# Preparation phase reordered on all four compute engines, with the arctanh chain split in two

A Trainium2 kernel in raw Bass, reviewed for correctness before it was run.

## The reference

~~~python
import numpy as np
import jax
import jax.numpy as jnp
def _softmax(x, axis=-1):
    return jax.nn.softmax(x, axis=axis)
def _gelu(x):
    return jax.nn.gelu(x, approximate=True)
def _silu(x):
    return jax.nn.silu(x)
def _sigmoid(x):
    return jax.nn.sigmoid(x)
def _layernorm(x, axis=-1, eps=1e-05):
    m = jnp.mean(x, axis=axis, keepdims=True)
    v = jnp.var(x, axis=axis, keepdims=True)
    return (x - m) / jnp.sqrt(v + eps)
def _scatter_add(tgt, idx, src, axis=0):
    return tgt.at[idx].add(src)
def _segment_sum(src, seg, n):
    return jax.ops.segment_sum(src, seg, n)
kernel_name = 'mk_adaln_ffn_d1_seqx_r8_ff8b64'
def setup_inputs(seed: int=0):
    np.random.seed(seed)
    _w = jnp.asarray
    def _rec_inputs():
        import jax
        import jax.numpy as jnp
        _rk = jax.random.key(seed)
        x = -7.109e-05 + 0.9999 * jax.random.normal(jax.random.fold_in(_rk, 1), (32, 32, 256), jnp.float32)
        _lenS = 32 - jax.random.randint(jax.random.fold_in(_rk, 7), (32,), 0, max(1, 32 // 4) + 1, jnp.int32)
        _lenS2 = 32 - jax.random.randint(jax.random.fold_in(_rk, 8), (32,), 0, max(1, 32 // 4) + 1, jnp.int32)
        itok_B_1_198 = jax.random.randint(jax.random.fold_in(_rk, 11), (32,), 1, 199, jnp.int32)
        return (x, itok_B_1_198)
    x, itok_B_1_198 = _rec_inputs()
    def _L0_cond_setup():
        import jax, jax.numpy as jnp
        import numpy as np
        B, C, T = (128, 32, 256)
        S, D = (200, 32)
        key = jax.random.key(seed)
        k1, k2, k3 = jax.random.split(key, 3)
        x = jax.random.normal(k1, (B, C, T), dtype=jnp.float32)
        conditions = jax.random.randint(k2, (B,), 0, S, dtype=jnp.int64)
        weights = jax.random.normal(k3, (S, C, D), dtype=jnp.float32) / jnp.sqrt(jnp.float32(C))
        return {'x': x, 'conditions': conditions, 'weights': weights}
    _L0_cond_all = _L0_cond_setup()
    _L0_cond_in = {k: v for k, v in _L0_cond_all.items() if k in ('weights',)}
    del _L0_cond_all
    def _L0_ffn_setup():
        import jax, jax.numpy as jnp
        import numpy as np
        EPS = 1e-08
        def _rmsnorm(x, g):
            return g * (x * jax.lax.rsqrt(jnp.mean(x * x, axis=-1, keepdims=True) + EPS))
        def _act_quant(x):
            scale = 127.0 / jnp.clip(jnp.max(jnp.abs(x), axis=-1, keepdims=True), 0.0001, None)
            y = jnp.clip(jnp.round(x * scale), -128, 127) / scale
            return x + jax.lax.stop_gradient(y - x)
        def _ternary_quant(w):
            s = jnp.mean(jnp.abs(w))
            wq = jnp.round(jnp.tanh(w / (s + EPS))) * jnp.arctanh(s)
            return w + jax.lax.stop_gradient(wq - w)
        def _linear_bit(x, w, g):
            xq = _act_quant(_rmsnorm(x, g))
            wq = _ternary_quant(w)
            return jnp.einsum('bsd,od->bso', xq, wq)
        key = jax.random.key(seed)
        k = jax.random.split(key, 4)
        B, S, D, H = (4, 256, 256, 1024)
        std_up = float(np.sqrt(2.0 / (D + H)))
        std_dn = float(np.sqrt(2.0 / (H + D)))
        return {'x': jax.random.normal(k[0], (B, S, D), dtype=jnp.float32), 'w1': jax.random.normal(k[1], (H, D), dtype=jnp.float32) * std_up, 'g1': jnp.ones((D,), dtype=jnp.float32), 'w2': jax.random.normal(k[2], (H, D), dtype=jnp.float32) * std_up, 'g2': jnp.ones((D,), dtype=jnp.float32), 'w3': jax.random.normal(k[3], (D, H), dtype=jnp.float32) * std_dn, 'g3': jnp.ones((H,), dtype=jnp.float32)}
    _L0_ffn_all = _L0_ffn_setup()
    _L0_ffn_in = {k: v for k, v in _L0_ffn_all.items() if k in ('w1', 'g1', 'w2', 'g2', 'w3', 'g3')}
    del _L0_ffn_all
    return {'x': x, 'itok_B_1_198': itok_B_1_198, 'L0_cond_weights': _L0_cond_in['weights'], 'L0_ffn_w1': _L0_ffn_in['w1'], 'L0_ffn_g1': _L0_ffn_in['g1'], 'L0_ffn_w2': _L0_ffn_in['w2'], 'L0_ffn_g2': _L0_ffn_in['g2'], 'L0_ffn_w3': _L0_ffn_in['w3'], 'L0_ffn_g3': _L0_ffn_in['g3']}
def reference(x, itok_B_1_198, L0_cond_weights, L0_ffn_w1, L0_ffn_g1, L0_ffn_w2, L0_ffn_g2, L0_ffn_w3, L0_ffn_g3):
    import jax
    import jax.numpy as jnp
    def _L0_cond_ref(x, conditions, weights):
        import jax, jax.numpy as jnp
        import numpy as np
        B, C, T = (128, 32, 256)
        S, D = (200, 32)
        w = weights[conditions]
        return jnp.einsum('bct,bcd->bdt', x, w)
    def _L0_ffn_ref(x, w1, g1, w2, g2, w3, g3):
        import jax, jax.numpy as jnp
        import numpy as np
        EPS = 1e-08
        def _rmsnorm(x, g):
            return g * (x * jax.lax.rsqrt(jnp.mean(x * x, axis=-1, keepdims=True) + EPS))
        def _act_quant(x):
            scale = 127.0 / jnp.clip(jnp.max(jnp.abs(x), axis=-1, keepdims=True), 0.0001, None)
            y = jnp.clip(jnp.round(x * scale), -128, 127) / scale
            return x + jax.lax.stop_gradient(y - x)
        def _ternary_quant(w):
            s = jnp.mean(jnp.abs(w))
            wq = jnp.round(jnp.tanh(w / (s + EPS))) * jnp.arctanh(s)
            return w + jax.lax.stop_gradient(wq - w)
        def _linear_bit(x, w, g):
            xq = _act_quant(_rmsnorm(x, g))
            wq = _ternary_quant(w)
            return jnp.einsum('bsd,od->bso', xq, wq)
        swish = jax.nn.silu(_linear_bit(x, w1, g1))
        x_v = _linear_bit(x, w2, g2)
        h = swish * x_v
        return _linear_bit(h, w3, g3)
    x = x + _L0_ffn_ref(_L0_cond_ref(x, itok_B_1_198, L0_cond_weights), L0_ffn_w1, L0_ffn_g1, L0_ffn_w2, L0_ffn_g2, L0_ffn_w3, L0_ffn_g3)
    return x
_drawn_inputs = setup_inputs
def setup_inputs(seed=0):
    import zlib
    import numpy as np
    out = dict(_drawn_inputs(seed))
    spreads = {'L0_ffn_g1': (1.0, 0.2), 'L0_ffn_g2': (1.0, 0.2), 'L0_ffn_g3': (1.0, 0.2)}
    factors = {}
    for name, (base, spread) in spreads.items():
        noise = np.random.default_rng([zlib.crc32(name.encode()), seed]).standard_normal(out[name].shape)
        drawn = base * np.exp(spread * noise) if base else spread * noise
        out[name] = jnp.asarray(drawn.astype(out[name].dtype))
    for name, factor in factors.items():
        out[name] = (out[name] * factor).astype(out[name].dtype)
    return out
~~~

## The kernel before

This version passed the check below.

~~~python
import concourse.bass as bass
from concourse import mybir
from contextlib import ExitStack
FP32 = mybir.dt.float32
BF16 = mybir.dt.bfloat16
FP16 = mybir.dt.float16
INT32 = mybir.dt.int32
UINT32 = mybir.dt.uint32
ALU = mybir.AluOpType
ACT = mybir.ActivationFunctionType
AX = mybir.AxisListType
P = 128
BATCH, CHAN, FEAT = 32, 32, 256
HID = 1024
TOKENS = BATCH * CHAN
TILES = TOKENS // P
PAIRS = TILES // 2
PER_TILE = P // CHAN
KD = FEAT // P
KH = HID // P
HALF = HID // 2
EPS = 1e-8
QMAX = 127.0
FLOOR = 1e-4
FLOOR_STEP = FLOOR / QMAX
OFFSET = 1536.0
ROUNDER = float(2 ** 23 + 0x6600)
def adaln_ffn(nc, x, cond, cond_w, w1, g1, w2, g2, w3, g3, out):
    ctx = ExitStack()
    with ctx:
        def sb(name, shape, dt=FP32):
            return ctx.enter_context(nc.sbuf_tensor(name, shape, dt))
        def sem(name):
            return ctx.enter_context(nc.semaphore(name))
        def low_half(ap):
            return ap.bitcast(FP16).rearrange("p (n two) -> p n two", two=2)[:, :, 0]
        x_sb = sb("x_sb", [P, TILES, FEAT])
        w_sb = [sb("w1_sb", [P, KH, FEAT]), sb("w2_sb", [P, KH, FEAT]), sb("w3_sb", [P, KD, HID])]
        cond_i = sb("cond_i", [PER_TILE, TILES], INT32)
        ident = sb("ident", [P, P], FP16)
        ones = sb("ones", [P, P])
        group32 = sb("group32", [PER_TILE, P])
        part_i = sb("part_i", [P, 1], INT32)
        chan_i = sb("chan_i", [P, 1], INT32)
        rounder = sb("rounder", [P, 1])
        neg_offset = sb("neg_offset", [P, 1])
        minus_one = sb("minus_one", [P, 3])
        roots = sb("roots", [P, 2, 2])
        cond_f = sb("cond_f", [PER_TILE, TILES])
        row_idx = sb("row_idx", [P, TILES], INT32)
        cw_rows = sb("cw_rows", [P, TILES, CHAN])
        cw_diag = sb("cw_diag", [P, TILES, P])
        g12 = sb("g12", [P, 2, FEAT])
        g3_all = sb("g3_all", [P, HID])
        abs_junk = sb("abs_junk", [P, 6, HID], BF16)
        abs_sum = sb("abs_sum", [P, 6])
        mean_abs = sb("mean_abs", [P, 3])
        inv_mean = sb("inv_mean", [P, 3])
        eps_mean = sb("eps_mean", [P, 3])
        w_t = [sb("w1_t", [P, KD, HID], BF16), sb("w2_t", [P, KD, HID], BF16), sb("w3_t", [P, KH, FEAT], BF16)]
        lg = sb("lg", [P, 10, 3])
        log_u = sb("log_u", [P, 3])
        atanh = sb("atanh", [P, 3])
        x_sq_junk = sb("x_sq_junk", [P, TILES, FEAT], BF16)
        h_sq_junk = sb("h_sq_junk", [P, 2, HID], BF16)
        xg = sb("xg", [P, 2, 2, 2, FEAT])
        xr = sb("xr", [P, 2, 2, 2, FEAT])
        x_ss = sb("x_ss", [P, PAIRS, 2])
        x_base = sb("x_base", [P, PAIRS, 2, 2])
        x_root = sb("x_root", [P, PAIRS, 2, 2])
        x_peak = sb("x_peak", [P, PAIRS, 2, 2])
        x_step = sb("x_step", [P, PAIRS, 2, 2])
        x_scale = sb("x_scale", [P, PAIRS, 2, 2])
        x_deq0 = sb("x_deq0", [P, PAIRS, 2, 2])
        x_deq = sb("x_deq", [P, 2, PAIRS, 2])
        xq_t = sb("xq_t", [P, 2, KD, TOKENS], BF16)
        gate = sb("gate", [P, 2, HID])
        hid = sb("hid", [P, 2, HID])
        hg = sb("hg", [P, 2, HID])
        hr = sb("hr", [P, 2, HID])
        hq_t = sb("hq_t", [P, 2, KH, P], BF16)
        h_ss = sb("h_ss", [P, 2])
        h_base = sb("h_base", [P, 2, 2])
        h_root = sb("h_root", [P, 2, 2])
        h_peak = sb("h_peak", [P, 2])
        h_step = sb("h_step", [P, 2])
        h_scale = sb("h_scale", [P, 2])
        h_deq0 = sb("h_deq0", [P, 2])
        h_deq = sb("h_deq", [P, 2])
        a_ps = ctx.enter_context(nc.psum_tensor("a_ps", [P, HID], FP32))
        v_ps = ctx.enter_context(nc.psum_tensor("v_ps", [P, HID], FP32))
        t_ps = [ctx.enter_context(nc.psum_tensor(f"t_ps{i}", [P, HID], FP16)) for i in range(2)]
        y_ps = [ctx.enter_context(nc.psum_tensor(f"y_ps{i}", [P, HALF], FP32)) for i in range(2)]
        xc_ps = [a_ps[:, i * HALF:(i + 1) * HALF].rearrange("p (t f) -> p t f", t=2) for i in range(2)]
        xt_ps = [v_ps[:, i * HALF:(i + 1) * HALF].bitcast(FP16) for i in range(2)]
        idx_ps = y_ps[1][:, 0:TILES]
        tot_ps = [y_ps[1][:, 16:17], y_ps[0][:, 16:17], y_ps[1][:, 18:19]]
        cond_in, g12_in, g3_in = sem("cond_in"), sem("g12_in"), sem("g3_in")
        w_in = [[sem(f"w{m + 1}_in{h}") for h in range(2)] for m in range(3)]
        x_in = [sem(f"x_in{p}") for p in range(PAIRS)]
        cw_in = [sem(f"cw_in{p}") for p in range(PAIRS)]
        stored = sem("stored")
        group_made, part_made, ones_made, ident_made = sem("group_made"), sem("part_made"), sem("ones_made"), sem("ident_made")
        xr_a, wq_a, neg_made = sem("xr_a"), sem("wq_a"), sem("neg_made")
        rounder_made, roots_made, diag_zero = sem("rounder_made"), sem("roots_made"), sem("diag_zero")
        cond_cast, chan_made, idx_summed, idx_ready = sem("cond_cast"), sem("chan_made"), sem("idx_summed"), sem("idx_ready")
        diag_ready = sem("diag_ready")
        abs_a, abs_v, tot_ready, mean_ready, inv_ready = sem("abs_a"), sem("abs_v"), sem("tot_ready"), sem("mean_ready"), sem("inv_ready")
        tanh_done, w_rounded, wt_ready, wq_ready = sem("tanh_done"), sem("w_rounded"), sem("wt_ready"), sem("wq_ready")
        lg_step, log_in, log_done, atanh_ready = sem("lg_step"), sem("log_in"), sem("log_done"), sem("atanh_ready")
        mean_step = sem("mean_step")
        xc_ready, xss_ready, xg_ready, xpeak_ready = sem("xc_ready"), sem("xss_ready"), sem("xg_ready"), sem("xpeak_ready")
        xbase_ready, xroot_ready, xstep_ready, xscale_ready = sem("xbase_ready"), sem("xroot_ready"), sem("xstep_ready"), sem("xscale_ready")
        xr_ready, xt_ready, xq_ready, xdeq0_ready, xdeq_ready = sem("xr_ready"), sem("xt_ready"), sem("xq_ready"), sem("xdeq0_ready"), sem("xdeq_ready")
        a_ready, v_ready, gate_ready, hid_ready = sem("a_ready"), sem("v_ready"), sem("gate_ready"), sem("hid_ready")
        hg_last = sem("hg_last")
        hss_ready, hg_ready, hbase_ready, hroot_ready = sem("hss_ready"), sem("hg_ready"), sem("hbase_ready"), sem("hroot_ready")
        hpeak_ready, hstep_ready, hscale_ready, hdeq0_ready, hdeq_ready = sem("hpeak_ready"), sem("hstep_ready"), sem("hscale_ready"), sem("hdeq0_ready"), sem("hdeq_ready")
        hr_ready, ht_ready, hq_ready, y_ready, out_ready = sem("hr_ready"), sem("ht_ready"), sem("hq_ready"), sem("y_ready"), sem("out_ready")
        block = ctx.enter_context(nc.Block())
        x_rows = x.rearrange("b c f -> (b c) f").rearrange("(t p) f -> p t f", p=P)
        out_rows = out.rearrange("b c f -> (b c) f").rearrange("(t p) f -> p t f", p=P)
        cond_rows = cond_w.rearrange("s c d -> (s c) d")
        w_rows = [w1.rearrange("(j p) d -> p j d", p=P), w2.rearrange("(j p) d -> p j d", p=P),
                  w3.rearrange("(c p) h -> p c h", p=P)]
        n_weights = HID * FEAT
        @block.sync
        def _(sp):
            def load_w(m, h):
                n = w_sb[m].shape[1] // 2
                sp.dma_start(w_sb[m][:, h * n:(h + 1) * n, :], w_rows[m][:, h * n:(h + 1) * n, :]).then_inc(w_in[m][h], 16)
            def load_x(p):
                sp.dma_start(x_sb[:, 2 * p:2 * p + 2, :], x_rows[:, 2 * p:2 * p + 2, :]).then_inc(x_in[p], 16)
            sp.dma_start(cond_i[:], cond.rearrange("(t b) -> b t", b=PER_TILE), allow_slow_non_contiguous=True).then_inc(cond_in, 16)
            load_w(0, 0)
            load_w(0, 1)
            load_w(1, 0)
            sp.wait_ge(w_in[0][0], 16)
            load_w(1, 1)
            sp.wait_ge(w_in[0][1], 16)
            load_x(0)
            sp.wait_ge(w_in[1][0], 16)
            for k, g in enumerate((g1, g2)):
                sp.dma_start(g12[:, k, :], g.partition_broadcast(P)).then_inc(g12_in, 16)
            sp.wait_ge(w_in[1][1], 16)
            load_x(1)
            sp.wait_ge(x_in[0], 16)
            load_w(2, 0)
            sp.wait_ge(x_in[1], 16)
            load_w(2, 1)
            sp.wait_ge(w_in[2][0], 16)
            load_x(2)
            sp.wait_ge(w_in[2][1], 16)
            load_x(3)
            sp.wait_ge(x_in[2], 16)
            sp.dma_start(g3_all[:], g3.partition_broadcast(P)).then_inc(g3_in, 16)
            for t in range(TILES):
                sp.wait_ge(out_ready, t + 1)
                sp.dma_start(out_rows[:, t, :], x_sb[:, t, :]).then_inc(stored, 16)
            sp.wait_ge(stored, 16 * TILES)
        @block.gpsimd
        def _(pool):
            pool.memset(group32[:], float(CHAN)).then_inc(group_made, 1)
            pool.wait_ge(group_made, 1)
            pool.affine_select(out=group32[:], in_=group32[:], compare_op=ALU.is_ge, fill=0.0, base=0,
                               pattern=[[1, P]], channel_multiplier=-CHAN).then_inc(group_made, 1)
            pool.wait_ge(group_made, 2)
            pool.affine_select(out=group32[:], in_=group32[:], compare_op=ALU.is_ge, fill=0.0, base=CHAN - 1,
                               pattern=[[-1, P]], channel_multiplier=CHAN).then_inc(group_made, 1)
            pool.iota(part_i[:], [[0, 1]], base=0, channel_multiplier=1).then_inc(part_made, 1)
            pool.memset(ones[:], 1.0).then_inc(ones_made, 1)
            pool.memset(ident[:], 0.0).then_inc(ident_made, 1)
            pool.wait_ge(ident_made, 1)
            pool.affine_select(out=ident[:], in_=ident[:], compare_op=ALU.not_equal, fill=1.0, base=0,
                               pattern=[[-1, P]], channel_multiplier=1).then_inc(ident_made, 1)
            pool.memset(rounder[:], ROUNDER).then_inc(rounder_made, 1)
            pool.memset(neg_offset[:], -OFFSET).then_inc(neg_made, 1)
            pool.memset(roots[:, 0, :], 0.5).then_inc(roots_made, 1)
            pool.memset(roots[:, 1, :], -0.5).then_inc(roots_made, 1)
            pool.memset(minus_one[:], -1.0).then_inc(roots_made, 1)
            pool.memset(cw_diag[:], 0.0).then_inc(diag_zero, 1)
            def gather(t):
                pool.indirect_dma_start(cw_rows[:, t, :], None, cond_rows,
                                        bass.IndirectOffsetOnAxis(ap=row_idx[:, t:t + 1].bitcast(UINT32), axis=0)
                                        ).then_inc(cw_in[t // 2], 16)
            def x_roots(p):
                pool.wait_ge(xss_ready, 2 * (p + 1))
                pool.tensor_scalar(x_base[:, p, 0, :], x_ss[:, p, :], FLOOR_STEP ** 2 / FEAT, FLOOR_STEP ** 2 * EPS,
                                   ALU.mult, ALU.add).then_inc(xbase_ready, 1)
                pool.tensor_scalar(x_base[:, p, 1, :], x_ss[:, p, :], 1.0 / FEAT, EPS,
                                   ALU.mult, ALU.add).then_inc(xbase_ready, 1)
                pool.wait_ge(xbase_ready, 2 * (p + 1))
                pool.tensor_tensor(x_root[:, p], x_base[:, p], roots[:], ALU.pow).then_inc(xroot_ready, 1)
            pool.wait_ge(idx_ready, 1)
            for t in range(TILES):
                gather(t)
            def round_w(m):
                pool.wait_ge(tanh_done, m + 1)
                pool.tensor_scalar(w_sb[m][:], w_sb[m][:], 1.0, ROUNDER, ALU.mult, ALU.add).then_inc(w_rounded, 1)
            def arctanh():
                n = [0]
                def link(ins):
                    ins.then_inc(lg_step, 1)
                    n[0] += 1
                    pool.wait_ge(lg_step, n[0])
                rest, inv_rest, ratio, y, u, u_less, over, inv_u, more, total = (lg[:, i, :] for i in range(10))
                pool.wait_ge(mean_ready, 3)
                link(pool.tensor_scalar(rest, mean_abs[:], -1.0, 1.0, ALU.mult, ALU.add))
                link(pool.tensor_tensor(inv_rest, rest, minus_one[:], ALU.pow))
                link(pool.tensor_tensor(ratio, mean_abs[:], inv_rest, ALU.mult))
                link(pool.tensor_scalar(y, ratio, 2.0, 0.0, ALU.mult, ALU.add))
                link(pool.tensor_scalar(u, ratio, 2.0, 1.0, ALU.mult, ALU.add))
                link(pool.tensor_scalar(u_less, u, 1.0, -1.0, ALU.mult, ALU.add))
                link(pool.tensor_tensor(over, y, u_less, ALU.subtract))
                link(pool.tensor_tensor(inv_u, u, minus_one[:], ALU.pow))
                link(pool.tensor_tensor(more, over, inv_u, ALU.mult))
                pool.wait_ge(log_done, 1)
                link(pool.tensor_tensor(total, log_u[:], more, ALU.add))
                pool.tensor_scalar(atanh[:], total, 0.5, 0.0, ALU.mult, ALU.add).then_inc(atanh_ready, 1)
                pool.wait_ge(atanh_ready, 1)
                pool.wait_ge(xdeq0_ready, PAIRS)
                for k in range(2):
                    pool.tensor_scalar(x_deq[:, k], x_deq0[:, :, k, :], atanh[:, k:k + 1], 1.0, ALU.mult, ALU.mult).then_inc(xdeq_ready, 1)
            pool.wait_ge(roots_made, 3)
            x_roots(0)
            x_roots(1)
            round_w(1)
            x_roots(2)
            x_roots(3)
            round_w(2)
            arctanh()
            def h_roots(t):
                b = t % 2
                pool.wait_ge(hss_ready, t + 1)
                pool.tensor_scalar(h_base[:, b, 0:1], h_ss[:, b:b + 1], FLOOR_STEP ** 2 / HID, FLOOR_STEP ** 2 * EPS,
                                   ALU.mult, ALU.add).then_inc(hbase_ready, 1)
                pool.tensor_scalar(h_base[:, b, 1:2], h_ss[:, b:b + 1], 1.0 / HID, EPS,
                                   ALU.mult, ALU.add).then_inc(hbase_ready, 1)
                pool.wait_ge(hbase_ready, 2 * (t + 1))
                if t >= 2:
                    pool.wait_ge(hdeq0_ready, t - 1)
                pool.tensor_tensor(h_root[:, b], h_base[:, b], roots[:, :, 0], ALU.pow).then_inc(hroot_ready, 1)
            pool.wait_ge(g3_in, 16)
            for t in range(TILES - 1):
                b = t % 2
                pool.wait_ge(hid_ready, t + 1)
                if t >= 2:
                    pool.wait_ge(hr_ready, t - 1)
                pool.tensor_tensor(hg[:, b], hid[:, b], g3_all[:], ALU.mult).then_inc(hg_ready, 1)
                h_roots(t)
            h_roots(TILES - 1)
        @block.scalar
        def _(act):
            nc.scalar.preload_act_table_set("silu_and_others")
            def abs_sum_half(m, h):
                n = w_sb[m].shape[1] // 2
                act.wait_ge(w_in[m][h], 16)
                v = w_sb[m][:, h * n:(h + 1) * n, :]
                act.activation(abs_junk[:, 2 * m + h].rearrange("p (a b) -> p a b", a=n), v, ACT.Abs,
                               accum_out=abs_sum[:, 2 * m + h:2 * m + h + 1]).then_inc(abs_a, 1)
            def tanh(m):
                act.wait_ge(inv_ready, m + 1)
                act.activation(w_sb[m][:], w_sb[m][:], ACT.Tanh, scale=inv_mean[:, m:m + 1]).then_inc(tanh_done, 1)
            def x_squares(p):
                act.wait_ge(xc_ready, p + 1)
                for i in range(2):
                    act.activation(x_sq_junk[:, 2 * p + i], xc_ps[p % 2][:, i, :], ACT.Square,
                                   accum_out=x_ss[:, p, i:i + 1]).then_inc(xss_ready, 1)
            def x_round(p):
                act.wait_ge(xscale_ready, p + 1)
                if p >= 2:
                    act.wait_ge(xt_ready, p - 1)
                for i in range(2):
                    act.activation(xr[:, p % 2, 1, i], xg[:, p % 2, 1, i], ACT.Identity, scale=x_scale[:, p, 1, i:i + 1],
                                   bias=rounder[:]).then_inc(xr_a, 1)
            def keep_w_a(m):
                act.wait_ge(wt_ready, 2 * m + 1)
                act.wait_ge(neg_made, 1)
                act.activation(w_t[m][:, :, 0:HALF], t_ps[0][:, :].rearrange("p (k n) -> p k n", k=KD), ACT.Identity,
                               bias=neg_offset[:]).then_inc(wq_a, 1)
            act.wait_ge(rounder_made, 1)
            abs_sum_half(0, 0)
            abs_sum_half(1, 0)
            tanh(0)
            x_squares(0)
            tanh(1)
            x_squares(1)
            keep_w_a(0)
            x_round(0)
            abs_sum_half(2, 0)
            x_squares(2)
            x_round(1)
            tanh(2)
            x_squares(3)
            keep_w_a(1)
            x_round(2)
            x_round(3)
            act.wait_ge(lg_step, 5)
            act.activation(log_u[:], lg[:, 4, :], ACT.Ln).then_inc(log_done, 1)
            nc.scalar.preload_act_table_set("silu_and_others")
            act.wait_ge(xdeq_ready, 2)
            def silu(t):
                act.wait_ge(a_ready, t + 1)
                if t >= 2:
                    act.wait_ge(hid_ready, t - 1)
                act.activation(gate[:, t % 2], a_ps[:], ACT.Silu,
                               scale=x_deq[:, 0, t // 2, t % 2:t % 2 + 1]).then_inc(gate_ready, 1)
            def squares(t):
                act.wait_ge(hid_ready, t + 1)
                if t >= 2:
                    act.wait_ge(hbase_ready, 2 * (t - 1))
                act.activation(h_sq_junk[:, t % 2], hid[:, t % 2], ACT.Square,
                               accum_out=h_ss[:, t % 2:t % 2 + 1]).then_inc(hss_ready, 1)
            def rounding(t):
                act.wait_ge(hscale_ready, t + 1)
                if t >= 2:
                    act.wait_ge(ht_ready, t - 1)
                act.activation(hr[:, t % 2], hg[:, t % 2], ACT.Identity, scale=h_scale[:, t % 2:t % 2 + 1],
                               bias=rounder[:]).then_inc(hr_ready, 1)
            silu(0)
            for t in range(TILES + 1):
                if t < TILES:
                    squares(t)
                if t + 1 < TILES:
                    silu(t + 1)
                if t >= 1:
                    rounding(t - 1)
        @block.vector
        def _(dve):
            dve.wait_ge(part_made, 1)
            dve.tensor_scalar(chan_i[:], part_i[:], CHAN - 1, None, ALU.bitwise_and).then_inc(chan_made, 1)
            dve.wait_ge(cond_in, 16)
            dve.tensor_copy(cond_f[:], cond_i[:]).then_inc(cond_cast, 1)
            dve.wait_ge(chan_made, 1)
            dve.wait_ge(idx_summed, 1)
            dve.tensor_tensor(row_idx[:], idx_ps, chan_i[:].to_broadcast([P, TILES]), ALU.add).then_inc(idx_ready, 1)
            def abs_sum_half(m):
                n = w_sb[m].shape[1] // 2
                dve.wait_ge(w_in[m][1], 16)
                dve.tensor_reduce(abs_sum[:, 2 * m + 1:2 * m + 2], w_sb[m][:, n:, :], AX.XY, ALU.add,
                                  apply_absolute_value=True).then_inc(abs_v, 1)
            def diagonal(p):
                dve.wait_ge(cw_in[p], 32)
                for b in range(PER_TILE):
                    s = slice(b * CHAN, (b + 1) * CHAN)
                    dve.tensor_copy(cw_diag[s, 2 * p:2 * p + 2, s], cw_rows[s, 2 * p:2 * p + 2, :]).then_inc(diag_ready, 1)
            def mean(m):
                dve.wait_ge(tot_ready, m + 1)
                dve.tensor_scalar(mean_abs[:, m:m + 1], tot_ps[m], 1.0 / n_weights, None, ALU.mult).then_inc(mean_ready, 1)
                dve.wait_ge(mean_ready, m + 1)
                dve.tensor_scalar(eps_mean[:, m:m + 1], mean_abs[:, m:m + 1], EPS, None, ALU.add).then_inc(mean_step, 1)
                dve.wait_ge(mean_step, m + 1)
                dve.reciprocal(inv_mean[:, m:m + 1], eps_mean[:, m:m + 1]).then_inc(inv_ready, 1)
            def round_w(m):
                dve.wait_ge(tanh_done, m + 1)
                dve.tensor_scalar(w_sb[m][:], w_sb[m][:], ROUNDER, None, ALU.add).then_inc(w_rounded, 1)
            def keep_w(m, h):
                dve.wait_ge(wt_ready, 2 * m + h + 1)
                src = t_ps[h][:, :]
                if m < 2:
                    dst, src = w_t[m][:, :, h * HALF:(h + 1) * HALF], src.rearrange("p (k n) -> p k n", k=KD)
                else:
                    dst, src = w_t[m][:, h * 4:(h + 1) * 4, :], src.rearrange("p (j n) -> p j n", j=4)
                dve.tensor_scalar(dst, src, -OFFSET, None, ALU.add).then_inc(wq_ready, 1)
            def x_gains(p):
                dve.wait_ge(xss_ready, 2 * (p + 1))
                if p == 0:
                    dve.wait_ge(g12_in, 32)
                if p >= 2:
                    dve.wait_ge(xr_a, 2 * (p - 1))
                for k in range(2):
                    dve.tensor_tensor(xg[:, p % 2, k], xc_ps[p % 2],
                                      g12[:, k, :].unsqueeze(1).to_broadcast([P, 2, FEAT]), ALU.mult).then_inc(xg_ready, 1)
            def x_peak_of(p):
                dve.wait_ge(xg_ready, 2 * (p + 1))
                dve.tensor_reduce(x_peak[:, p], xg[:, p % 2], AX.X, ALU.max,
                                  apply_absolute_value=True).then_inc(xpeak_ready, 1)
            def x_scales(p):
                dve.wait_ge(xpeak_ready, p + 1)
                dve.wait_ge(xroot_ready, p + 1)
                dve.scalar_tensor_tensor(x_step[:, p], x_peak[:, p], 1.0 / QMAX,
                                         x_root[:, p, 0, :].unsqueeze(1).to_broadcast([P, 2, 2]), ALU.mult, ALU.max
                                         ).then_inc(xstep_ready, 1)
                dve.wait_ge(xstep_ready, p + 1)
                dve.reciprocal(x_scale[:, p], x_step[:, p]).then_inc(xscale_ready, 1)
                dve.tensor_tensor(x_deq0[:, p], x_step[:, p],
                                  x_root[:, p, 1, :].unsqueeze(1).to_broadcast([P, 2, 2]), ALU.mult).then_inc(xdeq0_ready, 1)
                dve.wait_ge(xscale_ready, p + 1)
                if p >= 2:
                    dve.wait_ge(xt_ready, p - 1)
                for i in range(2):
                    dve.tensor_scalar(xr[:, p % 2, 0, i], xg[:, p % 2, 0, i], x_scale[:, p, 0, i:i + 1], ROUNDER,
                                      ALU.mult, ALU.add).then_inc(xr_ready, 1)
            def x_keep(p):
                dve.wait_ge(xt_ready, p + 1)
                dve.tensor_scalar(xq_t[:, :, :, 2 * P * p:2 * P * (p + 1)].rearrange("p k c n -> p (k c) n"),
                                  xt_ps[p % 2].rearrange("p (s n) -> p s n", s=2 * KD), -OFFSET, None,
                                  ALU.add).then_inc(xq_ready, 1)
            abs_sum_half(0)
            abs_sum_half(1)
            mean(0)
            dve.wait_ge(diag_zero, 1)
            diagonal(0)
            mean(1)
            round_w(0)
            diagonal(1)
            x_gains(0)
            x_peak_of(0)
            keep_w(0, 1)
            x_scales(0)
            x_gains(1)
            x_peak_of(1)
            abs_sum_half(2)
            x_scales(1)
            x_keep(0)
            diagonal(2)
            x_gains(2)
            x_peak_of(2)
            mean(2)
            x_scales(2)
            x_keep(1)
            diagonal(3)
            x_gains(3)
            x_peak_of(3)
            keep_w(1, 1)
            x_scales(3)
            x_keep(2)
            x_keep(3)
            keep_w(2, 0)
            keep_w(2, 1)
            dve.wait_ge(xdeq_ready, 2)
            def hidden(t):
                dve.wait_ge(gate_ready, t + 1)
                dve.wait_ge(v_ready, t + 1)
                if t >= 2:
                    dve.wait_ge(hss_ready, t - 1)
                    dve.wait_ge(hg_ready, t - 1)
                dve.scalar_tensor_tensor(hid[:, t % 2], v_ps[:], x_deq[:, 1, t // 2, t % 2:t % 2 + 1], gate[:, t % 2],
                                         ALU.mult, ALU.mult).then_inc(hid_ready, 1)
            def peak_of(t):
                b = slice(t % 2, t % 2 + 1)
                if t < TILES - 1:
                    dve.wait_ge(hg_ready, t + 1)
                else:
                    dve.wait_ge(hg_last, 1)
                dve.tensor_reduce(h_peak[:, b], hg[:, t % 2], AX.X, ALU.max, apply_absolute_value=True).then_inc(hpeak_ready, 1)
            def step_of(t):
                b = slice(t % 2, t % 2 + 1)
                dve.wait_ge(hpeak_ready, t + 1)
                dve.wait_ge(hroot_ready, t + 1)
                dve.tensor_scalar(h_step[:, b], h_peak[:, b], 1.0 / QMAX, h_root[:, t % 2, 0:1],
                                  ALU.mult, ALU.max).then_inc(hstep_ready, 1)
            def scale_of(t):
                b = slice(t % 2, t % 2 + 1)
                dve.wait_ge(hstep_ready, t + 1)
                if t >= 2:
                    dve.wait_ge(hr_ready, t - 1)
                dve.reciprocal(h_scale[:, b], h_step[:, b]).then_inc(hscale_ready, 1)
                dve.tensor_scalar(h_deq0[:, b], h_step[:, b], h_root[:, t % 2, 1:2], atanh[:, 2:3],
                                  ALU.mult, ALU.mult).then_inc(hdeq0_ready, 1)
            def keep_h(t):
                dve.wait_ge(ht_ready, t + 1)
                if t >= 2:
                    dve.wait_ge(y_ready, t - 1)
                dve.tensor_scalar(hq_t[:, t % 2], t_ps[t % 2][:, :].rearrange("p (j n) -> p j n", j=KH), -OFFSET, None,
                                  ALU.add).then_inc(hq_ready, 1)
            def residual(t):
                dve.wait_ge(y_ready, t + 1)
                dve.wait_ge(hdeq0_ready, t + 1)
                dve.scalar_tensor_tensor(x_sb[:, t], y_ps[t % 2][:, 0:FEAT], h_deq0[:, t % 2:t % 2 + 1], x_sb[:, t],
                                         ALU.mult, ALU.add).then_inc(out_ready, 1)
            for t in range(TILES + 3):
                if t < TILES:
                    hidden(t)
                if t == TILES - 1:
                    dve.wait_ge(hid_ready, TILES)
                    dve.wait_ge(hr_ready, TILES - 2)
                    dve.wait_ge(g3_in, 16)
                    dve.tensor_tensor(hg[:, t % 2], hid[:, t % 2], g3_all[:], ALU.mult).then_inc(hg_last, 1)
                if 0 <= t - 1 < TILES:
                    peak_of(t - 1)
                if 0 <= t - 3:
                    residual(t - 3)
                if 0 <= t - 1 < TILES:
                    step_of(t - 1)
                if 0 <= t - 2 < TILES:
                    keep_h(t - 2)
                if 0 <= t - 1 < TILES:
                    scale_of(t - 1)
        @block.tensor
        def _(pe):
            pe.wait_ge(group_made, 3)
            pe.wait_ge(cond_cast, 1)
            pe.matmul(idx_ps, group32[:], cond_f[:], start=True, stop=True).then_inc(idx_summed, 1)
            def condition(p):
                pe.wait_ge(diag_ready, PER_TILE * (p + 1))
                pe.wait_ge(x_in[p], 16)
                if p >= 2:
                    pe.wait_ge(xg_ready, 2 * (p - 1))
                for i in range(2):
                    last = pe.matmul(xc_ps[p % 2][:, i, :], cw_diag[:, 2 * p + i, :], x_sb[:, 2 * p + i, :],
                                     start=True, stop=True)
                last.then_inc(xc_ready, 1)
            def total(m):
                if m == 0:
                    pe.wait_ge(idx_ready, 1)
                    pe.wait_ge(ones_made, 1)
                elif m == 2:
                    pe.wait_ge(mean_ready, 1)
                pe.wait_ge(abs_a, m + 1)
                pe.wait_ge(abs_v, m + 1)
                for h in range(2):
                    last = pe.matmul(tot_ps[m], ones[:], abs_sum[:, 2 * m + h:2 * m + h + 1], start=(h == 0), stop=(h == 1))
                last.then_inc(tot_ready, 1)
            def x_turn(p):
                pe.wait_ge(xr_ready, 2 * (p + 1))
                pe.wait_ge(xr_a, 2 * (p + 1))
                if p >= 2:
                    pe.wait_ge(xq_ready, p - 1)
                for k in range(2):
                    for c in range(KD):
                        for i in range(2):
                            o = ((k * KD + c) * 2 + i) * P
                            last = pe.transpose(xt_ps[p % 2][:, o:o + P], low_half(xr[:, p % 2, k, i, c * P:(c + 1) * P]), ident[:])
                last.then_inc(xt_ready, 1)
            def w_turn(m, h):
                pe.wait_ge(w_rounded, m + 1)
                if m > 0:
                    pe.wait_ge((wq_a, wq_ready)[h], m)
                for i in range(8):
                    if m < 2:
                        c, j = i // 4, i % 4
                        v = w_sb[m][:, 4 * h + j, c * P:(c + 1) * P]
                        o = (c * 4 + j) * P
                    else:
                        j, c = i // 2, i % 2
                        v = w_sb[m][:, c, (4 * h + j) * P:(4 * h + j + 1) * P]
                        o = (j * 2 + c) * P
                    last = pe.transpose(t_ps[h][:, o:o + P], low_half(v), ident[:])
                last.then_inc(wt_ready, 1)
            pe.wait_ge(ident_made, 2)
            total(0)
            condition(0)
            total(1)
            w_turn(0, 0)
            w_turn(0, 1)
            condition(1)
            x_turn(0)
            condition(2)
            total(2)
            x_turn(1)
            w_turn(1, 0)
            w_turn(1, 1)
            condition(3)
            x_turn(2)
            w_turn(2, 0)
            w_turn(2, 1)
            x_turn(3)
            def up(t, which):
                ps = (a_ps, v_ps)[which]
                for c in range(KD):
                    for n in range(2):
                        last = pe.matmul(ps[:, n * HALF:(n + 1) * HALF], xq_t[:, which, c, t * P:(t + 1) * P],
                                         w_t[which][:, c, n * HALF:(n + 1) * HALF], start=(c == 0), stop=(c == KD - 1))
                last.then_inc((a_ready, v_ready)[which], 1)
            def up_a(t):
                if t == 0:
                    pe.wait_ge(wq_a, 1)
                    pe.wait_ge(xq_ready, PAIRS)
                    pe.wait_ge(xg_ready, 2 * PAIRS)
                else:
                    pe.wait_ge(gate_ready, t)
                up(t, 0)
            def up_v(t):
                if t == 0:
                    pe.wait_ge(wq_a, 2)
                    pe.wait_ge(wq_ready, 2)
                else:
                    pe.wait_ge(hid_ready, t)
                up(t, 1)
            def h_turn(t):
                pe.wait_ge(hr_ready, t + 1)
                if t >= 2:
                    pe.wait_ge(hq_ready, t - 1)
                else:
                    pe.wait_ge(wq_ready, 3 + t)
                for j in range(KH):
                    last = pe.transpose(t_ps[t % 2][:, j * P:(j + 1) * P], low_half(hr[:, t % 2, j * P:(j + 1) * P]), ident[:])
                last.then_inc(ht_ready, 1)
            def down(t):
                pe.wait_ge(hq_ready, t + 1)
                if t >= 2:
                    pe.wait_ge(out_ready, t - 1)
                for j in range(KH):
                    last = pe.matmul(y_ps[t % 2][:, 0:FEAT], hq_t[:, t % 2, j, :], w_t[2][:, j, :], start=(j == 0), stop=(j == KH - 1))
                last.then_inc(y_ready, 1)
            up_a(0)
            up_v(0)
            for t in range(TILES + 3):
                if t + 1 < TILES:
                    up_a(t + 1)
                if 0 <= t - 3:
                    down(t - 3)
                if t + 1 < TILES:
                    up_v(t + 1)
                if 0 <= t - 2 < TILES:
                    h_turn(t - 2)
_INS = ["x", "itok_B_1_198", "L0_cond_weights", "L0_ffn_w1", "L0_ffn_g1", "L0_ffn_w2", "L0_ffn_g2", "L0_ffn_w3", "L0_ffn_g3"]
def kernel(**inputs):
    import numpy as np
    import concourse.bacc as bacc
    from concourse.bass_utils import run_bass_kernel_spmd
    nc = bacc.Bacc("TRN2", target_bir_lowering=False, num_devices=1)
    arrays, args = {}, []
    for name in _INS:
        a = np.ascontiguousarray(inputs[name])
        arrays[f"in_{name}"] = a
        args.append(nc.dram_tensor(f"in_{name}", a.shape, mybir.dt.from_np(a.dtype), kind="ExternalInput").ap())
    out = nc.dram_tensor("out", inputs["x"].shape, FP32, kind="ExternalOutput").ap()
    adaln_ffn(nc, *args, out)
    got = run_bass_kernel_spmd(nc, [arrays], core_ids=[0])
    return got.results[0]["out"]
~~~

## The change

The change shortens the preparation phase before the FFN main loop. Conditioning matmuls, their squares and the diagonal copies move earlier, so the activation statistics do not queue behind the weight transposes. The arctanh chain is cut into a start and an end, placed around the last `x_roots` on the Pool queue. Third-weight rounding and its transposes move to the end, since only the down projection needs them. No arithmetic changes.

~~~diff
--- before.py
+++ after.py
@@ -196,15 +196,15 @@
                 gather(t)
             def round_w(m):
                 pool.wait_ge(tanh_done, m + 1)
                 pool.tensor_scalar(w_sb[m][:], w_sb[m][:], 1.0, ROUNDER, ALU.mult, ALU.add).then_inc(w_rounded, 1)
-            def arctanh():
-                n = [0]
-                def link(ins):
-                    ins.then_inc(lg_step, 1)
-                    n[0] += 1
-                    pool.wait_ge(lg_step, n[0])
-                rest, inv_rest, ratio, y, u, u_less, over, inv_u, more, total = (lg[:, i, :] for i in range(10))
+            lg_steps = [0]
+            def link(ins):
+                ins.then_inc(lg_step, 1)
+                lg_steps[0] += 1
+                pool.wait_ge(lg_step, lg_steps[0])
+            rest, inv_rest, ratio, y, u, u_less, over, inv_u, more, total = (lg[:, i, :] for i in range(10))
+            def arctanh_start():
                 pool.wait_ge(mean_ready, 3)
                 link(pool.tensor_scalar(rest, mean_abs[:], -1.0, 1.0, ALU.mult, ALU.add))
                 link(pool.tensor_tensor(inv_rest, rest, minus_one[:], ALU.pow))
                 link(pool.tensor_tensor(ratio, mean_abs[:], inv_rest, ALU.mult))
@@ -213,8 +213,9 @@
                 link(pool.tensor_scalar(u_less, u, 1.0, -1.0, ALU.mult, ALU.add))
                 link(pool.tensor_tensor(over, y, u_less, ALU.subtract))
                 link(pool.tensor_tensor(inv_u, u, minus_one[:], ALU.pow))
                 link(pool.tensor_tensor(more, over, inv_u, ALU.mult))
+            def arctanh_end():
                 pool.wait_ge(log_done, 1)
                 link(pool.tensor_tensor(total, log_u[:], more, ALU.add))
                 pool.tensor_scalar(atanh[:], total, 0.5, 0.0, ALU.mult, ALU.add).then_inc(atanh_ready, 1)
                 pool.wait_ge(atanh_ready, 1)
@@ -225,11 +226,12 @@
             x_roots(0)
             x_roots(1)
             round_w(1)
             x_roots(2)
+            arctanh_start()
             x_roots(3)
+            arctanh_end()
             round_w(2)
-            arctanh()
             def h_roots(t):
                 b = t % 2
                 pool.wait_ge(hss_ready, t + 1)
                 pool.tensor_scalar(h_base[:, b, 0:1], h_ss[:, b:b + 1], FLOOR_STEP ** 2 / HID, FLOOR_STEP ** 2 * EPS,
@@ -282,17 +284,17 @@
             abs_sum_half(0, 0)
             abs_sum_half(1, 0)
             tanh(0)
             x_squares(0)
+            x_squares(1)
             tanh(1)
-            x_squares(1)
+            abs_sum_half(2, 0)
             keep_w_a(0)
+            x_squares(2)
             x_round(0)
-            abs_sum_half(2, 0)
-            x_squares(2)
             x_round(1)
+            x_squares(3)
             tanh(2)
-            x_squares(3)
             keep_w_a(1)
             x_round(2)
             x_round(3)
             act.wait_ge(lg_step, 5)
@@ -401,28 +403,28 @@
             mean(0)
             dve.wait_ge(diag_zero, 1)
             diagonal(0)
             mean(1)
+            diagonal(1)
             round_w(0)
-            diagonal(1)
             x_gains(0)
             x_peak_of(0)
+            diagonal(2)
+            abs_sum_half(2)
             keep_w(0, 1)
             x_scales(0)
             x_gains(1)
             x_peak_of(1)
-            abs_sum_half(2)
+            diagonal(3)
+            mean(2)
+            x_gains(2)
             x_scales(1)
+            x_peak_of(2)
             x_keep(0)
-            diagonal(2)
-            x_gains(2)
-            x_peak_of(2)
-            mean(2)
+            x_gains(3)
             x_scales(2)
+            x_peak_of(3)
             x_keep(1)
-            diagonal(3)
-            x_gains(3)
-            x_peak_of(3)
             keep_w(1, 1)
             x_scales(3)
             x_keep(2)
             x_keep(3)
@@ -541,22 +543,22 @@
             pe.wait_ge(ident_made, 2)
             total(0)
             condition(0)
             total(1)
+            condition(1)
             w_turn(0, 0)
             w_turn(0, 1)
-            condition(1)
-            x_turn(0)
             condition(2)
             total(2)
-            x_turn(1)
+            condition(3)
+            x_turn(0)
             w_turn(1, 0)
             w_turn(1, 1)
-            condition(3)
+            x_turn(1)
             x_turn(2)
+            x_turn(3)
             w_turn(2, 0)
             w_turn(2, 1)
-            x_turn(3)
             def up(t, which):
                 ps = (a_ps, v_ps)[which]
                 for c in range(KD):
                     for n in range(2):
~~~

## The check

The check is the build for the chip, then a run in the instruction-level simulator with its race detector on. The run must end, and the outputs must be finite and agree with the reference within bounds. The ways it can end:

A. it passes
B. a data race: two accesses to the same memory (SBUF, PSUM or DRAM) that nothing orders, a PSUM bank conflict among them
C. a semaphore race: a wait that different increments can meet, or an increment or clear that is not ordered with a wait and can change what the wait sees
D. deadlock or hang: instructions wait on each other for ever, whether the build finds the cycle, the simulator stops, or the run times out
E. NaN or inf turns up in an output or on the way
F. wrong values: finite, but they differ from the reference by more than the check allows
G. a read of memory that was never written or still holds another tile's data, or an access out of bounds
H. the build refuses the kernel: no space, an operand or instruction that the hardware rules do not allow, or a check of the builder such as low-precision accumulation
I. the chip stops the program with an error

## The review, before the run

**Deadlock.** The new queues were walked against each other.
- PE runs condition(0), total(1), condition(1), w_turn(0,·), condition(2), total(2), condition(3), x_turn(0), w_turn(1,·), x_turn(1..3), w_turn(2,·).
- condition(2) and condition(3) need `xg_ready` 2 and 4, from x_gains(0) and x_gains(1). Both sit ahead of anything on DVE that needs those matmuls.
- x_gains(2) needs `xr_a` 2 from x_round(0), which needs x_scales(0). x_gains(3) needs `xr_a` 4, from x_round(1), after x_scales(1).
- Pool's arctanh_end needs `log_done` and `xdeq0_ready` 4. ACT reaches Ln after x_round(3), and DVE reaches x_scales(3) after keep_w(1,1). Neither needs round_w(2), which now follows. No cycle.

**PSUM.**
- `xc_ps` reuse is held by `pe.wait_ge(xg_ready, 2 * (p - 1))`. x_gains itself waits for `xss_ready`, so ACT and DVE do not meet in a bank.
- `xt_ps` reuse is held by `xq_ready` p-1.
- `t_ps` reuse is held by `wq_a` and `wq_ready`; the w_turn and keep_w order is unchanged.
- `tot_ps[2]` shares a bank with `tot_ps[0]` and waits on `mean_ready`.

**Counts.** `lg_step` is still nine links plus one, and `u` is link 5, as ACT's wait assumes. `wt_ready`, `xt_ready` and `xss_ready` each have one producing engine in unchanged order. `xr` reuse waits on `xt_ready` p-1.

**`w_rounded`, the place that deserves the least trust.** It is the one semaphore here incremented from two engines. DVE's round_w(0) adds one, and Pool's round_w(1) and round_w(2) add one each. PE waits by count: `pe.wait_ge(w_rounded, m + 1)`. The wait for 1 must mean that DVE has rounded `w_sb[0]`.

Before the change the order was forced:
1. Pool's round_w(1) followed x_roots(1), which needs `xss_ready` 4.
2. That needs x_squares(1), hence condition(1) on PE.
3. condition(1) stood behind w_turn(0,0) and w_turn(0,1), so PE's wait for 1 had already passed on DVE's increment.

After the change condition(1) stands before w_turn(0,0). Pool's round_w(1) now requires:
- `xss_ready` 4, from x_squares(1), from condition(1), from `diag_ready` 8, from diagonal(1);
- `tanh_done` 2, from tanh(1), from `inv_ready` 2, from mean(1).

On DVE both mean(1) and diagonal(1) now precede round_w(0). Nothing in Pool's chain passes through round_w(0) or PE's wait. The two increments are unordered, and either can bring the count to 1. If Pool's came first, PE would transpose `w_sb[0]` while DVE still had to add ROUNDER.

In likely timing DVE wins. round_w(0) is about 1.1 µs for 2048 fp32 elements after diagonal(1), while Pool waits for condition(1), x_squares(1) and a roughly 2 µs tanh(1). Values would therefore probably be right, but only by timing; a check of semaphore order should report it. The wait for 2 is safer, because round_w(2) comes after `xdeq0_ready` 4 and so after round_w(0).

**`xg`, second doubt.** x_gains(3) overwrites `xg[:, 1]`. x_scales(1) on the same DVE queue reads `xg[:, 1, 0, i]` shortly before. Formerly x_keep(1) stood between and waited on x_turn(1), which waits on `xr_ready` 4. Now x_keep(0) stands there, and `xr_a` 4 follows only from `xscale_ready` 2. Queue order alone covers this write after read. An in-order stream makes it plausible, but a strict detector could object. It comes later in the run than `w_rounded`. x_gains(2) against x_scales(0) is better covered, by mean(2)'s waits on later DVE instructions.

**Other.** Shapes, dtypes, operand rules and numerics are untouched. ACT still reloads its table set after Ln. `atanh` reaches DVE through `xdeq_ready`.

Chances: A 0.16, B 0.16, C 0.61, D 0.02, E 0.01, F 0.02, G 0.01, H 0.005, I 0.005.

Forecast: C

## The result

The version failed with a semaphore race.

~~~text
SemaphoreRace: Pool (I-149) increments semaphore 139:w_rounded from 1 to 2 and is not ordered after PE (I-688)'s wait for it >= 1, which can be met by DVE (I-410) (incremented it to 1) and also by this update: on hardware the wait may pass after either.
~~~

## The repair

A later version passed the same check. Against the failing version:

~~~diff
--- before.py
+++ after.py
@@ -63,8 +63,8 @@
         atanh = sb("atanh", [P, 3])
         x_sq_junk = sb("x_sq_junk", [P, TILES, FEAT], BF16)
         h_sq_junk = sb("h_sq_junk", [P, 2, HID], BF16)
-        xg = sb("xg", [P, 2, 2, 2, FEAT])
-        xr = sb("xr", [P, 2, 2, 2, FEAT])
+        xg = sb("xg", [P, PAIRS, 2, 2, FEAT])
+        xr = sb("xr", [P, PAIRS, 2, 2, FEAT])
         x_ss = sb("x_ss", [P, PAIRS, 2])
         x_base = sb("x_base", [P, PAIRS, 2, 2])
         x_root = sb("x_root", [P, PAIRS, 2, 2])
@@ -106,7 +106,7 @@
         cond_cast, chan_made, idx_summed, idx_ready = sem("cond_cast"), sem("chan_made"), sem("idx_summed"), sem("idx_ready")
         diag_ready = sem("diag_ready")
         abs_a, abs_v, tot_ready, mean_ready, inv_ready = sem("abs_a"), sem("abs_v"), sem("tot_ready"), sem("mean_ready"), sem("inv_ready")
-        tanh_done, w_rounded, wt_ready, wq_ready = sem("tanh_done"), sem("w_rounded"), sem("wt_ready"), sem("wq_ready")
+        tanh_done, w_rounded, wt_ready, wq_ready = sem("tanh_done"), [sem(f"w{m + 1}_rounded") for m in range(3)], sem("wt_ready"), sem("wq_ready")
         lg_step, log_in, log_done, atanh_ready = sem("lg_step"), sem("log_in"), sem("log_done"), sem("atanh_ready")
         mean_step = sem("mean_step")
         xc_ready, xss_ready, xg_ready, xpeak_ready = sem("xc_ready"), sem("xss_ready"), sem("xg_ready"), sem("xpeak_ready")
@@ -196,7 +196,7 @@
                 gather(t)
             def round_w(m):
                 pool.wait_ge(tanh_done, m + 1)
-                pool.tensor_scalar(w_sb[m][:], w_sb[m][:], 1.0, ROUNDER, ALU.mult, ALU.add).then_inc(w_rounded, 1)
+                pool.tensor_scalar(w_sb[m][:], w_sb[m][:], 1.0, ROUNDER, ALU.mult, ALU.add).then_inc(w_rounded[m], 1)
             lg_steps = [0]
             def link(ins):
                 ins.then_inc(lg_step, 1)
@@ -270,10 +270,8 @@
                                    accum_out=x_ss[:, p, i:i + 1]).then_inc(xss_ready, 1)
             def x_round(p):
                 act.wait_ge(xscale_ready, p + 1)
-                if p >= 2:
-                    act.wait_ge(xt_ready, p - 1)
                 for i in range(2):
-                    act.activation(xr[:, p % 2, 1, i], xg[:, p % 2, 1, i], ACT.Identity, scale=x_scale[:, p, 1, i:i + 1],
+                    act.activation(xr[:, p, 1, i], xg[:, p, 1, i], ACT.Identity, scale=x_scale[:, p, 1, i:i + 1],
                                    bias=rounder[:]).then_inc(xr_a, 1)
             def keep_w_a(m):
                 act.wait_ge(wt_ready, 2 * m + 1)
@@ -355,7 +353,7 @@
                 dve.reciprocal(inv_mean[:, m:m + 1], eps_mean[:, m:m + 1]).then_inc(inv_ready, 1)
             def round_w(m):
                 dve.wait_ge(tanh_done, m + 1)
-                dve.tensor_scalar(w_sb[m][:], w_sb[m][:], ROUNDER, None, ALU.add).then_inc(w_rounded, 1)
+                dve.tensor_scalar(w_sb[m][:], w_sb[m][:], ROUNDER, None, ALU.add).then_inc(w_rounded[m], 1)
             def keep_w(m, h):
                 dve.wait_ge(wt_ready, 2 * m + h + 1)
                 src = t_ps[h][:, :]
@@ -368,14 +366,12 @@
                 dve.wait_ge(xss_ready, 2 * (p + 1))
                 if p == 0:
                     dve.wait_ge(g12_in, 32)
-                if p >= 2:
-                    dve.wait_ge(xr_a, 2 * (p - 1))
                 for k in range(2):
-                    dve.tensor_tensor(xg[:, p % 2, k], xc_ps[p % 2],
+                    dve.tensor_tensor(xg[:, p, k], xc_ps[p % 2],
                                       g12[:, k, :].unsqueeze(1).to_broadcast([P, 2, FEAT]), ALU.mult).then_inc(xg_ready, 1)
             def x_peak_of(p):
                 dve.wait_ge(xg_ready, 2 * (p + 1))
-                dve.tensor_reduce(x_peak[:, p], xg[:, p % 2], AX.X, ALU.max,
+                dve.tensor_reduce(x_peak[:, p], xg[:, p], AX.X, ALU.max,
                                   apply_absolute_value=True).then_inc(xpeak_ready, 1)
             def x_scales(p):
                 dve.wait_ge(xpeak_ready, p + 1)
@@ -388,10 +384,8 @@
                 dve.tensor_tensor(x_deq0[:, p], x_step[:, p],
                                   x_root[:, p, 1, :].unsqueeze(1).to_broadcast([P, 2, 2]), ALU.mult).then_inc(xdeq0_ready, 1)
                 dve.wait_ge(xscale_ready, p + 1)
-                if p >= 2:
-                    dve.wait_ge(xt_ready, p - 1)
                 for i in range(2):
-                    dve.tensor_scalar(xr[:, p % 2, 0, i], xg[:, p % 2, 0, i], x_scale[:, p, 0, i:i + 1], ROUNDER,
+                    dve.tensor_scalar(xr[:, p, 0, i], xg[:, p, 0, i], x_scale[:, p, 0, i:i + 1], ROUNDER,
                                       ALU.mult, ALU.add).then_inc(xr_ready, 1)
             def x_keep(p):
                 dve.wait_ge(xt_ready, p + 1)
@@ -523,10 +517,10 @@
                     for c in range(KD):
                         for i in range(2):
                             o = ((k * KD + c) * 2 + i) * P
-                            last = pe.transpose(xt_ps[p % 2][:, o:o + P], low_half(xr[:, p % 2, k, i, c * P:(c + 1) * P]), ident[:])
+                            last = pe.transpose(xt_ps[p % 2][:, o:o + P], low_half(xr[:, p, k, i, c * P:(c + 1) * P]), ident[:])
                 last.then_inc(xt_ready, 1)
             def w_turn(m, h):
-                pe.wait_ge(w_rounded, m + 1)
+                pe.wait_ge(w_rounded[m], 1)
                 if m > 0:
                     pe.wait_ge((wq_a, wq_ready)[h], m)
                 for i in range(8):
~~~

## Which parts matter

Each of these was run through the same check:

- the repair without its part at lines 378 to 378 (from `dve.tensor_reduce(x_peak[:, p], xg[:, p % 2], AX.X, ALU.max,`) of the failing version: passed the check
- only the part of the repair at lines 273 to 276 (from `if p >= 2:`) of the failing version: was refused by the build ("IndexError: index 2 for dimension 1 is out of range [0, 2) for [128, 2, 2, 2, 256]. Note bass does not support negative indexing. /   line 620, in kernel: adaln_ffn(nc, *args, out) /   line 254, in adaln_ffn: @block.scalar")
- only the part of the repair at lines 378 to 378 (from `dve.tensor_reduce(x_peak[:, p], xg[:, p % 2], AX.X, ALU.max,`) of the failing version: was refused by the build ("IndexError: index 2 for dimension 1 is out of range [0, 2) for [128, 2, 2, 2, 256]. Note bass does not support negative indexing. /   line 622, in kernel: adaln_ffn(nc, *args, out) /   line 330, in adaln_ffn: @block.vector")
- only the part of the repair at lines 391 to 529 (from `if p >= 2:`) of the failing version: was refused by the build ("IndexError: index 2 for dimension 1 is out of range [0, 2) for [128, 2, 2, 2, 256]. Note bass does not support negative indexing. /   line 620, in kernel: adaln_ffn(nc, *args, out) /   line 330, in adaln_ffn: @block.vector")
- the repair without its part at lines 66 to 67 (from `xg = sb("xg", [P, 2, 2, 2, FEAT])`) of the failing version: was refused by the build ("IndexError: index 2 for dimension 1 is out of range [0, 2) for [128, 2, 2, 2, 256]. Note bass does not support negative indexing. /   line 616, in kernel: adaln_ffn(nc, *args, out) /   line 254, in adaln_ffn: @block.scalar")
- the repair without its part at lines 273 to 276 (from `if p >= 2:`) of the failing version: produced NaN or inf ("NonfiniteError: v_ps has 65536 nan elements, 50%")

## Why

**The fault.** `w_rounded` counts three increments from two engines. DVE's `round_w(0)` adds one, and Pool's `round_w(1)` and `round_w(2)` add one each. PE waits by count in `w_turn`: `pe.wait_ge(w_rounded, m + 1)`. For m = 0 the wait for 1 is meant to say that DVE has rounded `w_sb[0]`, but any first increment meets it.

**Before the change** the order was forced through PE's queue:
1. Pool's `round_w(1)` stands behind `x_roots(1)`, which waits for `xss_ready` 4.
2. The fourth increment comes from `x_squares(1)`, which waits for `xc_ready` 2, the increment of `condition(1)`.
3. `condition(1)` stood on PE behind `w_turn(0, 0)` and `w_turn(0, 1)`. PE had therefore passed its wait for 1, on DVE's increment, before Pool could start.

**After the change** `condition(1)` stands in front of `w_turn(0, 0)`. Pool's `round_w(1)` now needs two things:
- `xss_ready` 4, which comes through `condition(1)` and `diagonal(1)`;
- `tanh_done` 2, which comes through `tanh(1)` and `mean(1)`.

On DVE, `diagonal(1)` and `mean(1)` both stand before `round_w(0)`. Neither path passes through `round_w(0)` or PE's wait, so the increments are unordered.

In the simulated run DVE was first: the message says DVE "incremented it to 1" and Pool went "from 1 to 2". The tool objects because Pool's update is "not ordered after PE (I-688)'s wait for it >= 1" and could have met that wait instead.

**The later waits.** Pool's `round_w(2)` follows `arctanh_end()`, which waits for `xdeq0_ready` 4. That follows DVE's `round_w(0)` and `keep_w(1, 1)`, so the third increment cannot stand in for an earlier one.

**The repair.** Four edits bear on the message:
- the declaration `[sem(f"w{m + 1}_rounded") for m in range(3)]`;
- the two `.then_inc(w_rounded[m], 1)`, on Pool and DVE;
- `pe.wait_ge(w_rounded[m], 1)` on PE.

Each semaphore now has a single increment from a single engine, so the wait on `w_rounded[0]` can only mean DVE's rounding. This is a cure. The two roundings remain unordered against each other, which is harmless because they write different weights.

**The rest of the repair** gives `xg` and `xr` a slot per pair and drops the reuse waits on `xr_a` and `xt_ready`. It adds no order between `round_w(1)` and PE's wait, so it cannot remove this message. The runs of parts say nothing about the semaphore split. One of them, lines 391 to 529, also holds the edit of PE's wait, but the build refused it on an index in the DVE block:
- The index edits tried alone, and the repair without the wider buffers, were refused with IndexError. Sizes and indices must move together.
- The repair without the `x_round` edit gave NaN. The old line fills only `xr` slots 0 and 1, while PE reads slot `p`, so slots 2 and 3 of that half are never written.
- The repair without the `x_peak_of` edit passed. There the peaks of pairs 2 and 3 come from slots 0 and 1. The same step feeds `x_scale` and `x_deq0`, so the result stays close. The pass shows that the check tolerates this, not that the line is right.

**Not settled.** No run applies the whole semaphore split alone. The runs of single parts leave out all or most of it, but the build refused them before any semaphore was checked. By the code, the four edits should by themselves remove this message (not run). Whether the failing version's double-buffered `xg`, held by DVE queue order between `x_scales(1)` and `x_gains(3)`, would then pass is also not shown.

## On a chip

Yes in principle: if Pool's increment landed first, PE could transpose the low halves of `w_sb[0]` before or while DVE adds ROUNDER, giving wrong first-layer weights with no semaphore error. This rests on the code and on the Trainium skill's "Trainium Architecture — The Big Picture", by which engines run in parallel and synchronise only through semaphores. In the simulated run DVE came first, and no chip run is shown, so how often it would happen is unknown.

## The review in hindsight

The review was right, and the deciding step was to ask who increments `w_rounded` before asking how high it counts: "It is the one semaphore here incremented from two engines." It then traced the old order through `condition(1)` standing behind `w_turn(0, ...)`, and showed that the new PE order removes that link while `diagonal(1)` and `mean(1)` both precede `round_w(0)` on DVE.

It also expected DVE to win on time, so that values would probably be right and a check of semaphore order would report the fault. The message agrees, with DVE taking the count to 1 and Pool to 2.

Its second doubt, `xg` held by DVE queue order alone, is neither confirmed nor refuted. The tool reported `w_rounded`, and the repair widened `xg` as well, so no run tests that doubt alone.

## What to carry to other kernels

When work is reordered across engine queues, list every semaphore that more than one engine increments. For each counted wait on it, find the chain that keeps a later increment from standing in for the expected one. That chain can run through an unrelated instruction's place in the waiting engine's queue, as `condition(1)` did here, and moving that instruction can break it without touching the semaphore. With one semaphore per item, as in the repair, no other item's increment can meet the wait. One per producer still relies on that producer's increments coming in order, which DMAs issued from one queue do not promise. When a buffer gets more slots, change its size and all its readers and writers together: a missed writer here gave NaN, while a missed reader still passed the check.
